# A change to a kernel

A Trainium2 kernel in raw Bass. Each change is traced through the code before it is run; then its result is given, and at the end why.

## The inputs

From the reference program:

~~~python
kernel_name = 'mk_rec_standalone_d1_rec_r8_4a066f'
_drawn_inputs = setup_inputs
def setup_inputs(seed: int=0):
    np.random.seed(seed)
    _w = jnp.asarray
    def _rec_inputs():
        import jax
        import jax.numpy as jnp
        _rk = jax.random.key(seed)
        r_x = -0.000292821 + 1.00034 * jax.random.normal(jax.random.fold_in(_rk, 1), (2048, 1024), jnp.float32)
        r_user_indices = jax.random.randint(jax.random.fold_in(_rk, 2), (2048,), 1, 9999, jnp.int32)
        r_item_indices = jax.random.randint(jax.random.fold_in(_rk, 3), (2048,), 2, 9994, jnp.int32)
        return (r_x, r_user_indices, r_item_indices)
    r_x, r_user_indices, r_item_indices = _rec_inputs()
    def _L0_rec_setup():
        import jax, jax.numpy as jnp
        import numpy as np
        IN_F = 1024
        OUT_F = 1024
        R = 16
        NUM_USERS = 1250
        NUM_ITEMS = 1250
        BATCH = 512
        SCALING = 32.0 / 16.0
        key = jax.random.key(seed)
        ks = jax.random.split(key, 9)
        return {'x': jax.random.normal(ks[0], (BATCH, IN_F), dtype=jnp.float32), 'user_indices': jax.random.randint(ks[1], (BATCH,), 0, NUM_USERS, dtype=jnp.int32), 'item_indices': jax.random.randint(ks[2], (BATCH,), 0, NUM_ITEMS, dtype=jnp.int32), 'W_base': jax.random.normal(ks[3], (OUT_F, IN_F), dtype=jnp.float32) * 0.02, 'b_base': jax.random.normal(ks[4], (OUT_F,), dtype=jnp.float32) * 0.02, 'A': jax.random.normal(ks[5], (R, IN_F), dtype=jnp.float32) * 0.02, 'B_user': jax.random.normal(ks[6], (NUM_USERS, OUT_F, R), dtype=jnp.float32) * 0.02, 'B_item': jax.random.normal(ks[7], (NUM_ITEMS, OUT_F, R), dtype=jnp.float32) * 0.02, 'W_common': jax.random.normal(ks[8], (OUT_F, R), dtype=jnp.float32) * 0.02}
    _L0_rec_all = _L0_rec_setup()
    _L0_rec_in = {k: v for k, v in _L0_rec_all.items() if k in ('W_base', 'b_base', 'A', 'B_user', 'B_item', 'W_common')}
    del _L0_rec_all
    return {'r_x': r_x, 'r_user_indices': r_user_indices, 'r_item_indices': r_item_indices, 'L0_rec_W_base': _L0_rec_in['W_base'], 'L0_rec_b_base': _L0_rec_in['b_base'], 'L0_rec_A': _L0_rec_in['A'], 'L0_rec_B_user': _L0_rec_in['B_user'], 'L0_rec_B_item': _L0_rec_in['B_item'], 'L0_rec_W_common': _L0_rec_in['W_common']}
def setup_inputs(seed=0):
    import zlib
    import numpy as np
    out = dict(_drawn_inputs(seed))
    spreads = {}
    factors = {}
    for name, (base, spread) in spreads.items():
        noise = np.random.default_rng([zlib.crc32(name.encode()), seed]).standard_normal(out[name].shape)
        drawn = base * np.exp(spread * noise) if base else spread * noise
        out[name] = jnp.asarray(drawn.astype(out[name].dtype))
    for name, factor in factors.items():
        out[name] = (out[name] * factor).astype(out[name].dtype)
    return out
~~~

## The kernel

This version passes the check below. Parts that the changes do not touch are left out, as marked.

~~~python
from contextlib import ExitStack
import concourse.bass as bass
from concourse import mybir
P = 128
BATCH, IN_F, OUT_F, R = 2048, 1024, 1024, 16
ROWS = 1250
TABLES = 2
KC = IN_F // P
BANK = 512
HALVES = OUT_F // BANK
TILES = BATCH // P
COLS = TILES * TABLES
UT = 2
UNITS = TILES // UT
US = UT * P
RING = 4
# ... lines 17 to 21 left out
SETS = 5
SINGLE = len(SINGLES)
BROUGHT = SINGLE
SETC = 7
ACC_OF = (0, 1, 2, 0, 1)
ACCS = 3
RB = 2
CHUNKS = R // RB
# ... lines 30 to 33 left out
WHO = 3
PARTS = 3
INFO = 2 * WHO + PARTS * R
MAINS = 3
BLOCKS = 8
# ... lines 39 to 47 stand in the diff
        return [(t, tab) for t in range(t0, t1)]
    ends = [max(t1 for of, t0, t1 in SINGLES if of == tab) for tab in range(TABLES)]
    return [(t, tab) for t in range(TILES) for tab in range(TABLES) if t >= ends[tab]]
BACK = cols_of(BROUGHT)
BACK_RUNS = ((0, 1), (1, len(BACK)))
FIRST_BACK = BACK[0][0]
BACK_TILES = TILES - FIRST_BACK
def brought_of(t):
# ... lines 56 to 61 stand in the diff
    return FIRST[h] if u == 0 else (h * n, (h + 1) * n)
def last_piece(u):
# ... lines 64 to 68 left out
def rec_kernel(nc, idx, x_t, w_t, a_t, bias, common_t, table, out):
    f32, f32r, i32, bf16 = mybir.dt.float32, mybir.dt.float32r, mybir.dt.int32, mybir.dt.bfloat16
    ALU, ACT, AX = mybir.AluOpType, mybir.ActivationFunctionType, mybir.AxisListType
    table_chunks = table.rearrange("n (c k) -> (n c) k", c=CHUNKS)
    ctx = ExitStack()
    with ctx:
        def sb(name, shape, dt=f32):
            return ctx.enter_context(nc.sbuf_tensor(name, shape, dt))
        def two(name, shape):
# ... lines 78 to 80 left out
            at, _ = nc.bump_sbuf(size)
# ... lines 82 to 85 left out
        def sem(name):
            return ctx.enter_context(nc.semaphore(name))
        x_raw, x_lo = two("x_lo", [P, RING, KC, US])
        w_raw, w_lo = two("w_lo", [P, KC, OUT_F])
        x_hi_raw, x_hi = two("x_hi", [P, RING, KC, US])
        acc = sb("acc", [P, ACCS, OUT_F])
        w_hi = sb("w_hi", [P, KC, OUT_F], f32r)
        sums = [acc[:, i, :] for i in ACC_OF]
        done_x = []
        for u, k0 in ((AFTER, 0), (AFTER + 1, KC // 2)):
            done_x.append(x_hi_raw[:, u % RING, :, :].rearrange("p k b -> p (k b)"))
            done_x.append(x_raw[:, u % RING, k0:KC, :].rearrange("p k b -> p (k b)"))
# ... lines 98 to 133 stand in the diff
        onehot = sb("onehot", [P, 2, SETC, P], bf16)
        fetch = sb("fetch", [P, SETS, CHUNKS], i32)
        to_row = sb("to_row", [P, SINGLE], i32)
# ... lines 137 to 143 stand in the diff
        longest = sb("longest", [P, 1])
        longest_i = sb("longest_i", [P, 1], i32)
# ... lines 146 to 150 left out
        over_fetch = sb("over_fetch", [P, TABLES, CHUNKS], i32)
        over_a = over_small[:, 128:128 + TABLES * R].rearrange("p (b r) -> p b r", r=R)
# ... lines 153 to 159 stand in the diff
        parts_ps = ps_b[:, 128 + 2 * WHO:128 + INFO].rearrange("p (h r) -> p h r", r=R)
        idx_loaded, a_loaded = sem("idx_loaded"), sem("a_loaded")
        x0_loaded = [sem(f"x0_loaded{i}") for i in range(len(FIRST))]
        x_loaded = [[sem(f"x_loaded{i}_{h}") for h in range(PIECES)] for i in range(RING)]
        w_loaded = [sem(f"w_loaded{k}") for k in range(KC)]
        w_half_loaded, x_first_hi, w_first_hi = sem("w_half_loaded"), sem("x_first_hi"), sem("w_first_hi")
        last_loaded, left_loaded = sem("last_loaded"), sem("left_loaded")
        gathered = [sem(f"gathered{i}") for i in range(SLOTS)]
        stored = [sem(f"stored{i}") for i in range(2)]
        added, set_written = sem("added"), sem("set_written")
        brought = [sem(f"brought{j}") for j in range(BACK_TILES)]
# ... lines 171 to 177 stand in the diff
        x_lo_done, w_lo_done, a_lo_done, shared_lo = sem("x_lo_done"), sem("w_lo_done"), sem("a_lo_done"), sem("shared_lo")
        common_spread, evacuated = sem("common_spread"), sem("evacuated")
        bank_a_filled, bank_a_taken = sem("bank_a_filled"), sem("bank_a_taken")
        bank_b_filled, bank_b_taken = sem("bank_b_filled"), sem("bank_b_taken")
        dve_step, in_set_ready, onehot_ready = sem("dve_step"), sem("in_set_ready"), sem("onehot_ready")
        a_split_ready, info_ready, low_ready = sem("a_split_ready"), sem("info_ready"), sem("low_ready")
        fetch_ready, back_ready = sem("fetch_ready"), sem("back_ready")
        rows_used, done_x_cleared, longest_ready = sem("rows_used"), sem("done_x_cleared"), sem("longest_ready")
        tile_done = sem("tile_done")
# ... lines 187 to 192 left out
        def turn_a(name):
            return TURNS_A.index(name)
        def turn_b(name):
            return TURNS_B.index(name)
# ... lines 197 to 201 left out
        def _(sp):
            def load_x(u, h):
                if u >= RING:
                    sp.wait_ge(tile_done, UT * (u - RING + 1))
                k0, k1 = piece_of(u, h)
                at, n = (u * KC + k0) * US, (k1 - k0) * US
                done = x0_loaded[h] if u == 0 else x_loaded[u % RING][h]
                sp.dma_start(x_piece(x_raw, u, h), x_t[:, at:at + n].rearrange("p (k b) -> p k b", b=US)).then_inc(done, 16)
            def load_w(k):
# ... lines 211 to 216 stand in the diff
            load_w(1)
            sp.dma_start(idx_i[:, :], idx).then_inc(idx_loaded, 16)
            sp.dma_start(a_raw[:, :, :], a_t).then_inc(a_loaded, 16)
# ... lines 220 to 232 left out
            for block_no, rows_of in enumerate((0, 0, 1, 1, 2, 2, 0, 1)):
                to = last_raw[block_no * R:(block_no + 1) * R, :]
# ... lines 235 to 239 left out
            for q in range(UT * HALVES):
                o = slice(q % HALVES * BANK, (q % HALVES + 1) * BANK)
                sp.dma_start(left_raw[q * LEFT:q * LEFT + R, :], common_t[:, o]).then_inc(left_loaded, 16)
                for bias_row in (BIAS_LO, BIAS_HI):
                    at = q * LEFT + bias_row
# ... lines 245 to 267 left out
        def _(pool):
# ... lines 269 to 272 left out
            pool.affine_select(out=below, in_=ones_f, compare_op=ALU.is_gt, fill=0.0, base=0,
                               pattern=[[1, P]], channel_multiplier=-1).then_inc(consts_ready, 1)
            pool.memset(table_at[:, :, 0:1], 0.0).then_inc(consts_ready, 1)
            pool.memset(table_at[:, :, 1:2], float(ROWS * CHUNKS)).then_inc(consts_ready, 1)
            pool.iota(position[:, :, :], pattern=[[0, SETS], [P, SETC]], base=0, channel_multiplier=1,
                      allow_small_or_imprecise_dtypes=True).then_inc(consts_ready, 1)
            pool.iota(who[:, :, :, 0, 0], pattern=[[0, TILES], [0, TABLES]], base=0, channel_multiplier=1,
                      allow_small_or_imprecise_dtypes=True).then_inc(who_ready, 1)
# ... lines 281 to 292 stand in the diff
            pool.memset(zero[:, :], 0.0).then_inc(cleared, 1)
            pool.wait_ge(cleared, 4)
# ... lines 295 to 375 left out
        def _(act):
            def make_x_hi(u, h):
                if u == 0:
                    act.wait_ge(x0_loaded[h], 16)
                else:
                    act.wait_ge(x_loaded[u % RING][h], 16 * (u // RING + (u % RING > 0)))
                act.activation(x_piece(x_hi, u, h), x_piece(x_raw, u, h), ACT.Copy).then_inc(x_hi_done, 1)
            def make_first_w_hi(o, loaded):
                act.wait_ge(loaded, 16)
                act.activation(w_hi[:, 0, o], w_raw[:, 0, o], ACT.Copy).then_inc(w_hi_done, 1)
            def make_w_hi(k):
# ... lines 387 to 393 stand in the diff
                act.wait_ge(a_rest_ready, u + 1)
                act.activation(a_parts[:, UT * u:UT * (u + 1), 1, :], a_rest[:, :, :], ACT.Copy).then_inc(a_part_done, 1)
            def spread_a(u):
# ... lines 397 to 399 left out
                if u >= 1:
                    act.wait_ge(bank_a_filled, turn_a(f"lt{u - 1}") + 1)
                split = a_split[:, u % 2, :, :].bitcast(f32)
# ... lines 403 to 408 stand in the diff
            def evacuate(n):
# ... lines 410 to 416 stand in the diff
                piece = done_x[n]
                act.activation(piece, zero[:, 0:1].broadcast_to([P, piece.shape[1]]), ACT.Copy).then_inc(done_x_cleared, 1)
            for half, loaded in enumerate((w_half_loaded, w_loaded[0])):
                o = slice(half * BANK, (half + 1) * BANK)
                act.dma_start(w_raw[:, 0, o], w_t[:, 0, o]).then_inc(loaded, 16)
            make_first_w_hi(slice(0, QUARTER), w_half_loaded)
            make_first_w_hi(half_of(1), w_loaded[0])
            make_x_hi(0, 1)
            make_w_hi(1)
# ... lines 426 to 432 stand in the diff
            make_x_hi(0, 4)
            make_x_hi(1, 0)
            make_x_hi(1, 1)
            make_w_hi(5)
            make_w_hi(6)
# ... lines 438 to 456 stand in the diff
            second_part(2)
# ... lines 458 to 463 stand in the diff
            second_part(3)
            spread_a(3)
            make_x_hi(4, 1)
# ... lines 467 to 472 stand in the diff
            second_part(4)
# ... lines 474 to 479 stand in the diff
            evacuate(5)
            copy_low(5)
# ... lines 482 to 487 stand in the diff
            evacuate(7)
            copy_low(6)
# ... lines 490 to 495 stand in the diff
            evacuate(9)
            clear_done_x(0)
# ... lines 498 to 504 left out
        def _(dve):
            steps = [0]
            def link(ins):
                steps[0] += 1
                ins.then_inc(dve_step, 1)
                dve.wait_ge(dve_step, steps[0])
            def make_x_lo(u, h):
                if high_pieces(u, h):
                    dve.wait_ge(x_hi_done, high_pieces(u, h))
                else:
                    dve.wait_ge(x_first_hi, 1)
                dve.tensor_tensor(x_piece(x_lo, u, h), x_piece(x_raw, u, h), x_piece(x_hi, u, h).bitcast(f32),
                                  ALU.subtract).then_inc(x_lo_done, 1)
            def make_first_w_lo(half):
                o = half_of(half)
                dve.wait_ge(w_hi_done, half + 1)
                dve.tensor_tensor(w_lo[:, 0, o], w_raw[:, 0, o], w_hi[:, 0, o].bitcast(f32),
                                  ALU.subtract).then_inc(w_lo_done, 1)
            def make_w_lo(k):
                dve.wait_ge(w_hi_done, k + 2)
                dve.tensor_tensor(w_lo[:, k, :], w_raw[:, k, :], w_hi[:, k, :].bitcast(f32),
                                  ALU.subtract).then_inc(w_lo_done, 1)
            def make_onehot(s):
# ... lines 528 to 534 stand in the diff
                dve.wait_ge(bank_b_filled, turn_b(f"rows{s}") + 1)
                n = SLOTS if s == 0 else 0
                done = dve.tensor_reduce(entry_who[:, s, :], who_ps, axis=AX.X, op=ALU.add)
                done.then_inc(bank_b_taken, 1)
                dve.wait_ge(bank_b_taken, turn_b(f"rows{s}") + 1)
# ... lines 540 to 544 left out
                dve.tensor_scalar(fetch[:, s, n:CHUNKS], chunk_no[:, n:CHUNKS], row_of, None,
                                  ALU.add).then_inc(fetch_ready, 1)
            def take_entries(s):
                dve.wait_ge(bank_b_filled, turn_b(f"ent{s}") + 1)
                dve.tensor_reduce(a_entry[:, s, :], parts_ps.rearrange("p h r -> p r h"),
# ... lines 550 to 568 stand in the diff
                    dve.wait_ge(common_spread, 2 * (u - 1))
                split = a_split[:, u % 2, :, :]
                dve.tensor_copy(split[:, :, 0:R], a_all[:, t0:t1, :]).then_inc(a_split_ready, 1)
                dve.wait_ge(a_split_ready, 2 * u + 1)
                dve.tensor_tensor(split[:, :, R:2 * R], a_all[:, t0:t1, :], split[:, :, 0:R].bitcast(f32),
                                  ALU.subtract).then_inc(a_split_ready, 1)
                dve.wait_ge(a_split_ready, 2 * (u + 1))
                split = split.bitcast(f32)
                def both(mask, n):
                    mask = mask[:, t0 * TABLES:t1 * TABLES].rearrange("p (t b) -> p t b", b=TABLES)
                    return mask.unsqueeze(3).broadcast_to([P, UT, TABLES, n])
                dve.wait_ge(a_part_done, 2 * u + 1)
                dve.tensor_tensor(a_rest[:, :, :], a_all[:, t0:t1, :], a_parts[:, t0:t1, 0, :],
                                  ALU.subtract).then_inc(a_rest_ready, 1)
                if u >= 1:
                    dve.wait_ge(bank_a_filled, turn_a(f"lt{u - 1}") + 1)
                dve.tensor_tensor(low[:, :, 0:4 * R].rearrange("p t (b r) -> p t b r", b=TABLES),
                                  split.unsqueeze(2).broadcast_to([P, UT, TABLES, 2 * R]),
                                  both(last_mask, 2 * R), ALU.mult).then_inc(low_ready, 1)
                dve.tensor_tensor(low[:, :, 6 * R:8 * R].rearrange("p t (b r) -> p t b r", b=TABLES),
                                  split[:, :, 0:R].unsqueeze(2).broadcast_to([P, UT, TABLES, R]),
                                  both(last_mask, R), ALU.mult).then_inc(low_ready, 1)
                dve.wait_ge(a_rest_ready, u + 1)
                dve.wait_ge(a_part_done, 2 * (u + 1))
# ... lines 593 to 599 stand in the diff
                    return dve.tensor_scalar(to, rows_r, a_r, None, ALU.mult)
                return dve.scalar_tensor_tensor(to, rows_r, a_r, to, ALU.mult, ALU.add)
            def row_products(s, chunks):
                to = sums[s]
                for c in chunks:
                    n = s * CHUNKS + c
                    if c == 0 and s >= ACCS:
                        dve.wait_ge(added, 16 * (s - ACCS + 1))
                    dve.wait_ge(gathered[n % SLOTS], 16 * (n // SLOTS + 1))
                    for j in range(RB):
                        r = c * RB + j
                        ins = multiply_rows(to, rows[:, n % SLOTS, j * OUT_F:(j + 1) * OUT_F], a_entry[:, s, r:r + 1], r == 0)
                        if j < RB - 1:
                            link(ins)
                    ins.then_inc(rows_used, 1)
                    dve.wait_ge(rows_used, n + 1)
            def sum_brought(t):
                of = brought_of(t)
# ... lines 618 to 623 stand in the diff
                dve.wait_ge(stored[t % 2], 16 * (t // 2))
                dve.tensor_tensor(out_sb[:, t % 2, o], from_psum, brought_sums[brought_of(t)[0]][:, o],
                                  ALU.add).then_inc(evacuated, 1)
            dve.wait_ge(x0_loaded[0], 16)
            dve.tensor_copy(x_piece(x_hi, 0, 0), x_piece(x_raw, 0, 0)).then_inc(x_first_hi, 1)
# ... lines 629 to 661 left out
            rank, in_all = rank_ps[:, :, 0:SETC], rank_ps[:, :, SETC]
# ... lines 663 to 666 left out
            dve.scalar_tensor_tensor(place[:, :, :], rank, 1.0, spare[:, :, :], ALU.add, ALU.add).then_inc(bank_b_taken, 1)
            dve.wait_ge(bank_b_taken, turn_b("rank") + 1)
            make_onehot(0)
            make_x_lo(0, 3)
# ... lines 671 to 748 stand in the diff
                sum_brought(t)
                if t < TILES - 1:
# ... lines 751 to 796 left out
        def _(pe):
            def wait_x_lo(u):
                pe.wait_ge(x_lo_done, low_pieces(u, last_piece(u)))
            def my_bank_a(name):
                if turn_a(name):
                    pe.wait_ge(bank_a_taken, turn_a(name))
            def my_bank_b(name):
                if turn_b(name):
                    pe.wait_ge(bank_b_taken, turn_b(name))
# ... lines 806 to 808 left out
            def rank_samples():
                pe.wait_ge(consts_ready, CONSTS)
                pe.wait_ge(in_set_ready, SINGLE + len(BACK_RUNS))
                for d in range(SETC, 0, -1):
                    pe.matmul(rank_ps[:, :, d:SETC + 1], ones, in_set[:, :, 0:SETC + 1 - d], start=(d == SETC),
                              stop=False, skip_group_check=True)
                pe.matmul(rank_ps[:, :, 0:SETC], below, in_set[:, :, :], start=False, stop=True,
# ... lines 816 to 826 stand in the diff
                pe.wait_ge(onehot_ready, s + 1)
                my_bank_b(f"rows{s}")
                for c, (t, tab) in enumerate(cols_of(s)):
                    done = pe.matmul(ps_b[:, 128:128 + 2 * WHO], onehot[:, s % 2, c, :],
                                     who[:, t, tab, :, :].rearrange("p w h -> p (w h)"), start=(c == 0),
                                     stop=(c == len(cols_of(s)) - 1))
                done.then_inc(bank_b_filled, 1)
            def pack_entries(s):
# ... lines 835 to 837 left out
                for c, (t, tab) in enumerate(cols_of(s)):
                    done = pe.matmul(ps_b[:, 128 + 2 * WHO:128 + INFO], onehot[:, s % 2, c, :],
# ... lines 840 to 842 left out
            def turn_low(u):
                pe.wait_ge(low_ready, 2 * (u + 1))
                pe.wait_ge(common_spread, 2 * (u + 1))
                my_bank_a(f"lt{u}")
                for j in range(UT):
                    pe.transpose(low_ps[:, j * P:(j + 1) * P], low[:, j, :], ident[:, :])
# ... lines 849 to 868 stand in the diff
                return done
            def first_tiles(k):
                h = [k0 <= k < k1 for k0, k1 in FIRST].index(True)
                o = [slice(half * BANK, (half + 1) * BANK) for half in range(HALVES)]
                x = [slice(j * P, (j + 1) * P) for j in range(UT)]
                if h:
                    pe.wait_ge(x_hi_done, high_pieces(0, h))
                else:
                    pe.wait_ge(x_first_hi, 1)
                for halves in ((0,), (1,)) if k == 0 else ((0, 1),):
                    pe.wait_ge(w_hi_done, halves[0] + 1 if k == 0 else k + 2)
                    if k == 0:
                        pe.wait_ge(w_first_hi, 1)
                    for half in halves:
                        for t in range(UT):
                            pe.matmul(main(t, half), x_hi[:, 0, k, x[t]], w_hi[:, k, o[half]], start=(k == 0), stop=False)
                    pe.wait_ge(x_lo_done, low_pieces(0, h))
                    for t in range(UT):
                        for half in halves:
                            pe.matmul(main(t, half), x_lo[:, 0, k, x[t]], w_hi[:, k, o[half]], start=False, stop=False)
                    pe.wait_ge(w_lo_done, halves[0] + 1 if k == 0 else k + 2)
                    for t in range(UT):
                        for half in halves:
                            pe.matmul(main(t, half), x_hi[:, 0, k, x[t]], w_lo[:, k, o[half]], start=False, stop=False)
            def left_of(u, starts, stop=False, tiles=range(UT)):
# ... lines 894 to 906 stand in the diff
                    done = pe.matmul(main(t, part), low_t[:, u % LOW_RING, j * P:(j + 1) * P],
                                     last_w[:, half_of(part)], start=False, stop=stop)
                return done
            pe.wait_ge(bf_ones_made, 1)
            keep_busy(40)
            for k in range(3):
                first_tiles(k)
            rank_samples()
            first_tiles(3)
            first_tiles(4)
# ... lines 917 to 942 stand in the diff
            base(3, range(0, 2))
            pack_entries(1)
            turn_low(3)
            base(3, range(2, KC)).then_inc(tile_done, 1)
            for u in range(2, UNITS):
                t0, t1 = UT * u, UT * u + 1
# ... lines 949 to 952 left out
                base(t0, range(0, 1))
                if u == 2:
# ... lines 955 to 966 stand in the diff
                    pack_entries(2)
                    base(t0, range(2, 5))
                    pack_rows(3)
# ... lines 970 to 976 stand in the diff
                    base(t0, range(3, 4))
                    turn_low(6)
                    base(t0, range(4, KC)).then_inc(tile_done, 1)
                    base(t1, range(0, 1))
# ... lines 981 to 987 stand in the diff
                    pack_entries(4)
                    base(t0, range(2, KC)).then_inc(tile_done, 1)
                    base(t1, range(0, KC)).then_inc(tile_done, 1)
                elif u == 6:
                    base(t0, range(1, KC)).then_inc(tile_done, 1)
                    base(t1, range(0, KC)).then_inc(tile_done, 1)
# ... lines 994 to 1022 left out
~~~

## The check

Each version is built for the chip and then run in the instruction-level simulator with its race detector on. The run must end, and the outputs must be finite and agree with the reference within bounds. A version can fail by a data race, a semaphore race, a deadlock, NaN or inf, wrong values, a read of memory that it has not written, or a refusal by the build. The simulator fills memory that was never written with NaN and refuses most reads of bytes that still belong to an earlier tile.

## Change 1, to the kernel above

~~~diff
--- before.py
+++ after.py
@@ -39,9 +39,13 @@
 LEFT = 32
 BIAS_LO, BIAS_HI = R, R + 1
 NLT = UT * P + P
-TURNS_A = tuple(f"lt{u}" for u in range(UNITS))
-TURNS_B = ("rank", "rows0", "at0", "at1", "at2", "rows1", "ent0", "at3", "ent1", "rows2", "at4", "at5", "ent2",
-           "rows3", "at6", "ent3", "rows4", "at7", "ent4")
+SIDE = (P - 2 * R) // 2
+MAIN_F = OUT_F - SIDE
+BESIDE = R + SIDE
+TURNS_A = ("at0", "at1", "lt0", "at2", "lt1", "at3", "lt2", "lt3", "at4", "lt4", "at5", "lt5", "at6", "lt6", "at7",
+           "lt7")
+TURNS_B = ("rank", "rows0", "tu0", "tu1", "tu2", "rows1", "ent0", "tu3", "ent1", "rows2", "tu4", "tu5", "ent2",
+           "rows3", "tu6", "ent3", "rows4", "tu7", "ent4")
 def cols_of(s):
     if s < SINGLE:
         tab, t0, t1 = SINGLES[s]
@@ -56,6 +60,8 @@
     return [j for j, (of, tab) in enumerate(BACK) if of == t]
 def half_of(part):
     return slice(part * BANK, (part + 1) * BANK)
+def sides_before(n):
+    return min(n, FIRST_BACK) - UT
 QUARTER = BANK // 2
 def piece_of(u, h):
     n = KC // PIECES
@@ -98,36 +104,31 @@
         brought_sums = [piece[:, at:at + OUT_F] for piece in done_x for at in range(0, piece.shape[1], OUT_F)]
         set_sums = nc.dram_tensor("set_sums", (P, OUT_F), f32).ap()
         rows = sb("rows", [P, SLOTS, CHUNK])
-        a_hl = sb("a_hl", [P, KC, 2 * R], f32r)
+        a_w = sb("a_w", [P, KC, 2, BESIDE], f32r)
         out_sb = sb("out_sb", [P, 2, OUT_F])
         last_raw = out_sb[:, 0, :]
         left_raw = out_sb[:, 1, 0:BANK]
         last_w = sb("last_w", [P, OUT_F], f32r)
         left_w = sb("left_w", [P, BANK], f32r)
-        a_turned = sb("a_turned", [P, UT, 2 * R])
-        a_all = sb("a_all", [P, TILES, R])
+        at_sb = sb("at_sb", [P, US])
+        a_side = sb("a_side", [P, TILES, BESIDE])
+        a_all = a_side[:, :, 0:R]
         a_split = sb("a_split", [P, 2, UT, 2 * R], f32r)
         low = sb("low", [P, UT, BLOCKS * R])
         left = sb("left", [P, UT, 2, LEFT])
         low_t = sb("low_t", [P, LOW_RING, NLT], f32r)
-        idx_i = sb("idx_i", [P, COLS], i32)
         row = sb("row", [P, COLS])
-        wrap = sb("wrap", [P, COLS])
         row_at = sb("row_at", [P, COLS])
         table_at = sb("table_at", [P, TILES, TABLES])
-        in_mask = sb("in_mask", [P, COLS])
         last_mask = sb("last_mask", [P, COLS])
         in_set = sb("in_set", [P, SETS, SETC], bf16)
-        out_set = sb("out_set", [P, SETS, SETC])
-        position = sb("position", [P, SETS, SETC])
         place = sb("place", [P, SETS, SETC])
         total = sb("total", [P, SETS])
         who = sb("who", [P, TILES, TABLES, WHO, 2], bf16)
         a_parts = sb("a_parts", [P, TILES, PARTS, R], bf16)
         a_rest = sb("a_rest", [P, UT, R])
-        row_or_absent = sb("row_or_absent", [P, COLS])
         entry_who = sb("entry_who", [P, SETS, WHO])
-        count = sb("count", [P, US], bf16)
+        count = sb("count", [P, P], bf16)
         ident = sb("ident", [P, P])
         chunk_no = sb("chunk_no", [P, CHUNKS])
         minus, zero = sb("minus", [P, 1]), sb("zero", [P, 1])
@@ -137,7 +138,10 @@
         back = sb("back", [P, len(BACK)], i32)
         a_entry = sb("a_entry", [P, SETS, R])
         ones_f = rows[:, 0, 0:P]
-        spare = rows[:, 3, 0:SETS * SETC].rearrange("p (s j) -> p s j", j=SETC)
+        spare, position, out_set = [rows[:, 3, i * P:i * P + SETS * SETC].rearrange("p (s j) -> p s j", j=SETC)
+                                    for i in range(3)]
+        idx_i, wrap, in_mask, row_or_absent = [rows[:, 3, i * P:i * P + COLS] for i in range(3, 7)]
+        idx_i = idx_i.bitcast(i32)
         ones = rows[:, 2, 0:P // 2].bitcast(bf16)
         below = rows[:, 2, P // 2:P].bitcast(bf16)
         a_raw = rows[:, 1, 0:KC * R].rearrange("p (k r) -> p k r", r=R)
@@ -153,7 +157,8 @@
         main_ps = [pb(f"main_ps{i}", [P, OUT_F]) for i in range(MAINS)]
         ps_a = pb("ps_a", [P, BANK])
         ps_b = pb("ps_b", [P, BANK])
-        at_ps = ps_b[0:2 * R, 0:US]
+        at_ps = ps_a[:, 0:US]
+        turned_ps = ps_b[:, 0:US]
         low_ps = ps_a[:, 0:NLT]
         rank_ps = ps_b[:, 64:64 + SETS * (SETC + 1)].rearrange("p (s j) -> p s j", j=SETC + 1)
         who_ps = ps_b[:, 128:128 + 2 * WHO].rearrange("p (w h) -> p w h", h=2)
@@ -171,7 +176,7 @@
         ones_made, consts_ready, cleared = sem("ones_made"), sem("consts_ready"), sem("cleared")
         CONSTS = 8
         who_ready, rows_known, WHO_STEPS = sem("who_ready"), sem("rows_known"), 6
-        at_turned, a_known = sem("at_turned"), sem("a_known")
+        side_cleared, side_ready, side_added = sem("side_cleared"), sem("side_ready"), sem("side_added")
         a_part_done, a_rest_ready = sem("a_part_done"), sem("a_rest_ready")
         bf_ones_made = sem("bf_ones_made")
         x_hi_done, w_hi_done, a_hi_done, shared_hi = sem("x_hi_done"), sem("w_hi_done"), sem("a_hi_done"), sem("shared_hi")
@@ -211,6 +216,8 @@
                 sp.dma_start(w_raw[:, k, :], w_t[:, k, :]).then_inc(w_loaded[k], 16)
             def store(t):
                 sp.wait_ge(evacuated, t + 1)
+                if UT <= t < FIRST_BACK:
+                    sp.wait_ge(side_added, sides_before(t + 1))
                 sp.dma_start(out[t * P:(t + 1) * P, :], out_sb[:, t % 2, :]).then_inc(stored[t % 2], 16)
             load_x(0, 0)
             load_x(0, 1)
@@ -281,12 +288,13 @@
             pool.iota(who[:, :, :, 0, 1], pattern=[[P, TILES], [0, TABLES]], base=0, channel_multiplier=0,
                       allow_small_or_imprecise_dtypes=True).then_inc(who_ready, 1)
             pool.memset(who[:, :, :, 2, 1], 0.0).then_inc(who_ready, 1)
-            pool.iota(count[:, :], pattern=[[1, US]], base=1, channel_multiplier=0,
+            pool.iota(count[:, :], pattern=[[1, P]], base=1, channel_multiplier=0,
                       allow_small_or_imprecise_dtypes=True).then_inc(consts_ready, 1)
             pool.iota(chunk_no[:, :], pattern=[[1, CHUNKS]], base=0, channel_multiplier=0,
                       allow_small_or_imprecise_dtypes=True).then_inc(consts_ready, 1)
             pool.affine_select(out=ident[:, :], in_=ones_f, compare_op=ALU.is_equal, fill=0.0, base=0,
                                pattern=[[1, P]], channel_multiplier=-1).then_inc(consts_ready, 1)
+            pool.memset(a_w[:, :, :, R:BESIDE].bitcast(f32), 0.0).then_inc(side_cleared, 1)
             pool.memset(left_raw, 0.0).then_inc(cleared, 1)
             pool.memset(left[:, :, :, :], 0.0).then_inc(cleared, 1)
             pool.memset(minus[:, :], 0.0).then_inc(cleared, 1)
@@ -387,7 +395,7 @@
                 act.wait_ge(w_loaded[k], 16)
                 act.activation(w_hi[:, k, :], w_raw[:, k, :], ACT.Copy).then_inc(w_hi_done, 1)
             def first_part(u):
-                act.wait_ge(a_known, u + 1)
+                act.wait_ge(bank_b_taken, turn_b(f"tu{u}") + 1)
                 act.activation(a_parts[:, UT * u:UT * (u + 1), 0, :], a_all[:, UT * u:UT * (u + 1), :],
                                ACT.Copy).then_inc(a_part_done, 1)
             def second_part(u):
@@ -403,6 +411,16 @@
                 act.activation(low[:, :, 4 * R:6 * R], split, ACT.Copy).then_inc(common_spread, 1)
                 act.activation(left[:, :, :, 0:R], split[:, :, 0:R].unsqueeze(2).broadcast_to([P, UT, 2, R]),
                                ACT.Copy).then_inc(common_spread, 1)
+            def copy_at(u):
+                act.wait_ge(bank_a_filled, turn_a(f"at{u}") + 1)
+                if u:
+                    act.wait_ge(bank_b_filled, turn_b(f"tu{u - 1}") + 1)
+                act.activation(at_sb[:, :], at_ps, ACT.Copy).then_inc(bank_a_taken, 1)
+            def put_side():
+                act.wait_ge(bank_a_filled, turn_a("at0") + 1)
+                act.activation(a_w[:, :, 0, R:BESIDE], w_hi[:, :, MAIN_F:OUT_F].bitcast(f32), ACT.Copy).then_inc(side_ready, 1)
+                act.wait_ge(w_lo_done, KC + 1)
+                act.activation(a_w[:, :, 1, R:BESIDE], w_raw[:, :, MAIN_F:OUT_F], ACT.Copy).then_inc(side_ready, 1)
             def copy_low(u):
                 act.wait_ge(bank_a_filled, turn_a(f"lt{u}") + 1)
                 act.activation(low_t[:, u % LOW_RING, :], low_ps, ACT.Copy).then_inc(bank_a_taken, 1)
@@ -410,7 +428,8 @@
                 act.wait_ge(tile_done, n + 1)
                 if n >= 2:
                     act.wait_ge(stored[n % 2], 16 * (n // 2))
-                act.activation(out_sb[:, n % 2, :], main_ps[n % MAINS][:, :], ACT.Copy).then_inc(evacuated, 1)
+                c = OUT_F if n < UT else MAIN_F
+                act.activation(out_sb[:, n % 2, 0:c], main_ps[n % MAINS][:, 0:c], ACT.Copy).then_inc(evacuated, 1)
             def clear_done_x(n):
                 act.wait_ge(cleared, 4)
                 act.wait_ge(tile_done, UT * (AFTER + n // 2 + 1))
@@ -426,7 +445,7 @@
             make_x_hi(0, 2)
             make_w_hi(2)
             act.wait_ge(a_loaded, 16)
-            act.activation(a_hl[:, :, 0:R], a_raw[:, :, :], ACT.Copy, scale=2.0).then_inc(a_hi_done, 1)
+            act.activation(a_w[:, :, 0, 0:R], a_raw[:, :, :], ACT.Copy, scale=2.0).then_inc(a_hi_done, 1)
             make_w_hi(3)
             make_x_hi(0, 3)
             make_w_hi(4)
@@ -438,19 +457,23 @@
             make_x_hi(2, 0)
             make_x_hi(2, 1)
             make_w_hi(7)
+            copy_at(0)
             act.wait_ge(last_loaded, 16 * BLOCKS)
             act.activation(last_w[:, :], last_raw, ACT.Copy).then_inc(shared_hi, 1)
             act.wait_ge(left_loaded, 16 * 3 * UT * HALVES)
             act.activation(left_w[:, :], left_raw, ACT.Copy).then_inc(shared_hi, 1)
+            put_side()
             first_part(0)
             second_part(0)
             spread_a(0)
+            copy_at(1)
+            make_x_hi(3, 0)
+            copy_low(0)
             first_part(1)
-            copy_low(0)
+            make_x_hi(3, 1)
             second_part(1)
             spread_a(1)
-            make_x_hi(3, 0)
-            make_x_hi(3, 1)
+            copy_at(2)
             act.wait_ge(shared_lo, 2)
             evacuate(0)
             first_part(2)
@@ -458,6 +481,7 @@
             evacuate(1)
             copy_low(1)
             spread_a(2)
+            copy_at(3)
             copy_low(2)
             make_x_hi(4, 0)
             first_part(3)
@@ -467,6 +491,7 @@
             evacuate(2)
             copy_low(3)
             evacuate(3)
+            copy_at(4)
             make_x_hi(5, 0)
             make_x_hi(5, 1)
             first_part(4)
@@ -474,6 +499,7 @@
             spread_a(4)
             evacuate(4)
             copy_low(4)
+            copy_at(5)
             first_part(5)
             second_part(5)
             spread_a(5)
@@ -482,6 +508,7 @@
             make_x_hi(6, 0)
             make_x_hi(6, 1)
             evacuate(6)
+            copy_at(6)
             first_part(6)
             second_part(6)
             spread_a(6)
@@ -490,6 +517,7 @@
             make_x_hi(7, 0)
             make_x_hi(7, 1)
             evacuate(8)
+            copy_at(7)
             first_part(7)
             second_part(7)
             spread_a(7)
@@ -528,7 +556,7 @@
                 if s >= 2:
                     dve.wait_ge(bank_b_filled, turn_b(f"ent{s - 2}") + 1)
                 n = len(cols_of(s))
-                dve.tensor_tensor(onehot[:, s % 2, 0:n, :], count[:, 0:P].unsqueeze(1).broadcast_to([P, n, P]),
+                dve.tensor_tensor(onehot[:, s % 2, 0:n, :], count[:, :].unsqueeze(1).broadcast_to([P, n, P]),
                                   place[:, s, 0:n].unsqueeze(2).broadcast_to([P, n, P]),
                                   ALU.is_equal).then_inc(onehot_ready, 1)
             def take_rows(s):
@@ -550,19 +578,16 @@
                                   axis=AX.X, op=ALU.add).then_inc(bank_b_taken, 1)
                 dve.wait_ge(bank_b_taken, turn_b(f"ent{s}") + 1)
                 link(dve.tensor_scalar(a_entry[:, s, :], a_entry[:, s, :], entry_who[:, s, 2:3], None, ALU.mult))
-            def turn_a_values(u):
-                t0, t1 = UT * u, UT * (u + 1)
-                dve.wait_ge(bank_b_filled, turn_b(f"at{u}") + 1)
-                at = at_ps.rearrange("r (t q s) -> r t q s", t=UT, s=2 * R)
-                last = P // (2 * R) - 1
-                for q in range(last + 1):
-                    to = a_turned[q * 2 * R:(q + 1) * 2 * R, :, :]
-                    dve.transpose(out=to, in_=at[:, :, q, :]).then_inc(at_turned if q < last else bank_b_taken, 1)
-                dve.wait_ge(at_turned, last * (u + 1))
-                dve.wait_ge(bank_b_taken, turn_b(f"at{u}") + 1)
-                dve.tensor_tensor(a_all[:, t0:t1, :], a_turned[:, :, 0:R], a_turned[:, :, R:2 * R],
-                                  ALU.add).then_inc(a_known, 1)
-                dve.wait_ge(a_known, u + 1)
+            def take_turned(u):
+                dve.wait_ge(bank_b_filled, turn_b(f"tu{u}") + 1)
+                dve.tensor_reduce(a_side[:, UT * u:UT * (u + 1), :],
+                                  turned_ps.rearrange("p (t h r) -> p t r h", t=UT, h=2),
+                                  axis=AX.X, op=ALU.add).then_inc(bank_b_taken, 1)
+                dve.wait_ge(bank_b_taken, turn_b(f"tu{u}") + 1)
+            def add_side(t):
+                dve.wait_ge(evacuated, t + 1)
+                dve.tensor_tensor(out_sb[:, t % 2, MAIN_F:OUT_F], main_ps[t % MAINS][:, MAIN_F:OUT_F],
+                                  a_side[:, t, R:BESIDE], ALU.add).then_inc(side_added, 1)
             def spread_values(u):
                 t0, t1 = UT * u, UT * (u + 1)
                 if u >= 2:
@@ -593,7 +618,7 @@
                 dve.tensor_tensor(a_parts[:, t0:t1, 2, :], a_rest[:, :, :], a_parts[:, t0:t1, 1, :],
                                   ALU.subtract).then_inc(info_ready, 1)
             def take_a(u):
-                turn_a_values(u)
+                take_turned(u)
                 spread_values(u)
             def multiply_rows(to, rows_r, a_r, start):
                 if start:
@@ -618,6 +643,8 @@
                 dve.wait_ge(brought[t - FIRST_BACK], 16 * len(of))
                 for j in of[1:]:
                     link(dve.tensor_tensor(brought_sums[of[0]], brought_sums[of[0]], brought_sums[j], ALU.add))
+                beside = brought_sums[of[0]][:, MAIN_F:OUT_F]
+                link(dve.tensor_tensor(beside, beside, a_side[:, t, R:BESIDE], ALU.add))
             def evacuate_with_sums(t, from_psum, o, turn):
                 dve.wait_ge(tile_done, turn + 1)
                 dve.wait_ge(evacuated, turn)
@@ -671,78 +698,90 @@
             make_w_lo(4)
             make_x_lo(0, 4)
             dve.wait_ge(a_hi_done, 1)
-            dve.scalar_tensor_tensor(a_hl[:, :, R:2 * R], a_raw[:, :, :], 2.0, a_hl[:, :, 0:R].bitcast(f32),
+            dve.scalar_tensor_tensor(a_w[:, :, 1, 0:R], a_raw[:, :, :], 2.0, a_w[:, :, 0, 0:R].bitcast(f32),
                                      ALU.mult, ALU.subtract).then_inc(a_lo_done, 1)
             make_w_lo(5)
             take_rows(0)
+            make_w_lo(6)
             make_x_lo(1, 0)
-            make_w_lo(6)
-            make_onehot(1)
+            make_w_lo(7)
             make_x_lo(1, 1)
-            turn_a_values(0)
-            make_x_lo(2, 0)
-            spread_values(0)
-            make_w_lo(7)
-            make_x_lo(2, 1)
-            turn_a_values(1)
             dve.wait_ge(shared_hi, 1)
             dve.tensor_tensor(last_w[6 * R:8 * R, :], last_raw[6 * R:8 * R, :], last_w[6 * R:8 * R, :].bitcast(f32),
                               ALU.subtract).then_inc(shared_lo, 1)
+            take_turned(0)
+            make_x_lo(2, 0)
+            spread_values(0)
             dve.wait_ge(shared_hi, 2)
             dve.wait_ge(cleared, 10)
             dve.scalar_tensor_tensor(left_w[:, :], left_w[:, :].bitcast(f32), minus[:, 0:1], left_raw,
                                      ALU.mult, ALU.add).then_inc(shared_lo, 1)
+            make_x_lo(2, 1)
+            make_onehot(1)
+            take_turned(1)
+            make_x_lo(3, 0)
             spread_values(1)
-            turn_a_values(2)
-            make_x_lo(3, 0)
+            make_x_lo(3, 1)
+            take_turned(2)
             spread_values(2)
             take_rows(1)
-            make_x_lo(3, 1)
             take_entries(0)
             row_products(0, range(0, 2))
+            make_onehot(2)
             take_a(3)
-            make_onehot(2)
             dve.tensor_scalar(back[:, :], place[:, BROUGHT, 0:len(BACK)], -1.0, None, ALU.add).then_inc(back_ready, 1)
             row_products(0, range(2, 4))
             take_entries(1)
             make_x_lo(4, 0)
             row_products(0, range(4, 5))
+            add_side(2)
             make_x_lo(4, 1)
             row_products(0, range(5, 7))
             take_rows(2)
+            add_side(3)
             row_products(0, range(7, CHUNKS))
-            row_products(1, range(0, 2))
+            row_products(1, range(0, 1))
             take_a(4)
+            row_products(1, range(1, 2))
             make_x_lo(5, 0)
             make_x_lo(5, 1)
-            row_products(1, range(2, 5))
+            row_products(1, range(2, 3))
+            add_side(4)
+            row_products(1, range(3, 4))
             make_onehot(3)
             take_a(5)
-            row_products(1, range(5, 7))
+            row_products(1, range(4, 7))
             take_entries(2)
+            add_side(5)
             row_products(1, range(7, CHUNKS))
             row_products(2, range(0, 1))
             make_x_lo(6, 0)
             row_products(2, range(1, 2))
             make_x_lo(6, 1)
             take_rows(3)
+            add_side(6)
             row_products(2, range(2, 4))
+            take_a(6)
             make_onehot(4)
-            row_products(2, range(4, 5))
-            take_a(6)
-            row_products(2, range(5, 7))
+            row_products(2, range(4, 7))
             take_entries(3)
             row_products(2, range(7, CHUNKS))
+            add_side(7)
             make_x_lo(7, 0)
             row_products(3, range(0, 1))
             make_x_lo(7, 1)
             take_rows(4)
-            row_products(3, range(1, 3))
+            add_side(8)
+            row_products(3, range(1, 2))
             take_a(7)
-            row_products(3, range(3, 6))
+            row_products(3, range(2, 6))
             take_entries(4)
+            add_side(9)
             row_products(3, range(6, CHUNKS))
-            row_products(4, range(0, CHUNKS))
+            add_side(10)
+            row_products(4, range(0, 5))
+            add_side(11)
+            row_products(4, range(5, CHUNKS))
             link(dve.tensor_reduce(longest[:, :], total[:, :], axis=AX.X, op=ALU.max))
             dve.tensor_copy(longest_i[:, :], longest[:, :]).then_inc(longest_ready, 1)
             for t in range(FIRST_BACK, TILES):
@@ -816,11 +855,24 @@
                           skip_group_check=True).then_inc(bank_b_filled, 1)
             def rank_a(u):
                 wait_x_lo(u)
-                my_bank_b(f"at{u}")
+                if u:
+                    pe.wait_ge(side_ready, 2)
+                my_bank_a(f"at{u}")
+                both = a_w.rearrange("p k h r -> p k (h r)")
                 for k in range(KC):
-                    pe.matmul(at_ps, a_hl[:, k, :], x_hi[:, u % RING, k, :], start=(k == 0), stop=False)
-                    done = pe.matmul(at_ps[0:R, :], a_hl[:, k, 0:R], x_lo[:, u % RING, k, :], start=False,
+                    if k:
+                        pe.matmul(at_ps[0:BESIDE, :], a_w[:, k, 0, :], x_lo[:, u % RING, k, :], start=False, stop=False)
+                    done = pe.matmul(at_ps, both[:, k, :], x_hi[:, u % RING, k, :], start=(k == 0),
                                      stop=(k == KC - 1))
+                    if k == 0:
+                        pe.matmul(at_ps[0:BESIDE, :], a_w[:, k, 0, :], x_lo[:, u % RING, k, :], start=False, stop=False)
+                done.then_inc(bank_a_filled, 1)
+            def turn_at(u):
+                pe.wait_ge(bank_a_taken, turn_a(f"at{u}") + 1)
+                my_bank_b(f"tu{u}")
+                for j in range(UT):
+                    t = slice(j * P, (j + 1) * P)
+                    done = pe.transpose(turned_ps[:, t], at_sb[:, t], ident[:, :])
                 done.then_inc(bank_b_filled, 1)
             def pack_rows(s):
                 pe.wait_ge(who_ready, WHO_STEPS)
@@ -849,20 +901,24 @@
                 done = pe.transpose(low_ps[:, UT * P:NLT], left[:, :, :, :].rearrange("p t c r -> p (t c r)"),
                                     ident[:, :])
                 done.then_inc(bank_a_filled, 1)
+            def wait_main(t):
+                if t >= MAINS:
+                    pe.wait_ge(evacuated, t - MAINS + 1)
+                    if UT <= t - MAINS < FIRST_BACK:
+                        pe.wait_ge(side_added, sides_before(t - MAINS + 1))
             def main(t, half):
                 return main_ps[t % MAINS][:, half * BANK:(half + 1) * BANK]
             def base_step(t, part, k, start=False, stop=False):
                 u, j = divmod(t, UT)
-                x, o = slice(j * P, (j + 1) * P), half_of(part)
-                to = main(t, part)
+                x, o = slice(j * P, (j + 1) * P), slice(part * BANK, BANK if part == 0 else MAIN_F)
+                to = main_ps[t % MAINS][:, o]
                 pe.matmul(to, x_hi[:, u % RING, k, x], w_hi[:, k, o], start=start, stop=False)
                 pe.matmul(to, x_hi[:, u % RING, k, x], w_lo[:, k, o], start=False, stop=False)
                 return pe.matmul(to, x_lo[:, u % RING, k, x], w_hi[:, k, o], start=False, stop=stop)
             def base(t, ks, start=False, parts=range(HALVES), stop=True):
                 if 0 in ks:
                     wait_x_lo(t // UT)
-                    if t >= MAINS:
-                        pe.wait_ge(evacuated, t - MAINS + 1)
+                    wait_main(t)
                 for k in ks:
                     for part in parts:
                         done = base_step(t, part, k, start and k == 0, stop and k == KC - 1)
@@ -894,13 +950,12 @@
                 pe.wait_ge(shared_lo, 2)
                 pe.wait_ge(bank_a_taken, turn_a(f"lt{u}") + 1)
                 for j in tiles:
-                    if UT * u + j >= MAINS:
-                        pe.wait_ge(evacuated, UT * u + j - MAINS + 1)
+                    wait_main(UT * u + j)
                 for j in tiles:
                     for half in range(HALVES):
                         q = slice((j * HALVES + half) * LEFT, (j * HALVES + half + 1) * LEFT)
                         pe.matmul(main(UT * u + j, half), low_t[q, u % LOW_RING, UT * P:NLT], left_w[q, :],
-                                  start=starts[j], stop=stop)
+                                  start=starts[j], stop=stop, skip_group_check=(UT * u + j == UT))
             def last_of(t, stop=False):
                 u, j = divmod(t, UT)
                 for part in range(HALVES):
@@ -917,26 +972,33 @@
             pack_rows(0)
             first_tiles(5)
             pe.wait_ge(a_lo_done, 1)
+            pe.wait_ge(side_cleared, 1)
             rank_a(0)
             first_tiles(6)
+            turn_at(0)
+            first_tiles(7)
             rank_a(1)
-            first_tiles(7)
+            base(2, range(0, 1), start=True)
+            turn_at(1)
             turn_low(0)
-            base(2, range(0, 1), start=True)
+            base(2, range(1, 2))
             rank_a(2)
             left_of(0, (False, False))
             last_of(0, stop=True).then_inc(tile_done, 1)
             last_of(1, stop=True).then_inc(tile_done, 1)
+            turn_at(2)
+            base(2, range(2, 3))
+            pack_rows(1)
             turn_low(1)
-            base(2, range(1, 2))
-            pack_rows(1)
-            base(2, range(2, 3))
+            base(2, range(3, 4))
             pack_entries(0)
-            base(2, range(3, 4))
-            turn_low(2)
             base(2, range(4, 5))
             rank_a(3)
-            base(2, range(5, KC), stop=False)
+            base(2, range(5, 6))
+            turn_low(2)
+            base(2, range(6, 7))
+            turn_at(3)
+            base(2, range(7, KC), stop=False)
             left_of(1, (False, True))
             last_of(2, stop=True).then_inc(tile_done, 1)
             last_of(3)
@@ -955,12 +1017,16 @@
                     pack_rows(2)
                     base(t0, range(1, 3))
                     rank_a(4)
-                    base(t0, range(3, KC)).then_inc(tile_done, 1)
+                    base(t0, range(3, 5))
+                    turn_at(4)
+                    base(t0, range(5, KC)).then_inc(tile_done, 1)
                     base(t1, range(0, 2))
                     turn_low(4)
                     base(t1, range(2, 4))
                     rank_a(5)
-                    base(t1, range(4, KC)).then_inc(tile_done, 1)
+                    base(t1, range(4, 6))
+                    turn_at(5)
+                    base(t1, range(6, KC)).then_inc(tile_done, 1)
                 elif u == 3:
                     base(t0, range(1, 2))
                     turn_low(5)
@@ -970,7 +1036,9 @@
                     base(t0, range(5, KC)).then_inc(tile_done, 1)
                     base(t1, range(0, 4))
                     rank_a(6)
-                    base(t1, range(4, KC)).then_inc(tile_done, 1)
+                    base(t1, range(4, 6))
+                    turn_at(6)
+                    base(t1, range(6, KC)).then_inc(tile_done, 1)
                 elif u == 4:
                     base(t0, range(1, 3))
                     pack_entries(3)
@@ -981,7 +1049,9 @@
                     pack_rows(4)
                     base(t1, range(1, 4))
                     rank_a(7)
-                    base(t1, range(4, KC)).then_inc(tile_done, 1)
+                    base(t1, range(4, 6))
+                    turn_at(7)
+                    base(t1, range(6, KC)).then_inc(tile_done, 1)
                 elif u == 5:
                     base(t0, range(1, 2))
                     turn_low(7)
~~~

### Trace

1. The diff, in order.
 - Constants: SIDE=(128-32)/2=48, MAIN_F=976, BESIDE=64. TURNS_A now mixes `at` and `lt`; TURNS_B has `tu` for `at`.
 - Buffers: `a_w` replaces `a_hl`; `at_sb` and `a_side` are new; `position`, `out_set`, `idx_i`, `wrap`, `in_mask` and `row_or_absent` move into `rows[:, 3, ...]`; `count` shrinks.
 - PSUM: `at_ps` moves to `ps_a`; `turned_ps` is in `ps_b`.
 - Semaphores: `side_cleared`, `side_ready`, `side_added` replace `at_turned`, `a_known`.
 - SP: `store` also waits for `side_added`. Pool: memset of the `a_w` sides.
 - ACT: `copy_at`, `put_side`, a narrower `evacuate`, a new order.
 - DVE: `take_turned`, `add_side`, an added sum in `sum_brought`, a new order.
 - PE: `rank_a` is 128 wide, `turn_at`, `wait_main`, a `base_step` that stops at column 976, a group-check skip for tile 2.

2. Shapes. `a_w` is [128, 8, 2, 64], so `both[:, k, :]` has 128 columns: hi A (16), hi side (48), lo A (16), lo side (48). `at_ps` is [128, 256] fp32, 1 KiB, inside one bank. The x_lo matmuls go to partitions 0-63. For k=0 the full matmul with start comes first; for k=7 the full one with stop comes last. After the transpose, `"p (t h r) -> p t r h"` with t=2, h=2, r=64 covers 256 columns, and the sum over h gives hi·hi + hi·lo + lo·hi. The arithmetic is right.

3. Are columns 976-1023 complete? Tiles 0 and 1 use full-width `first_tiles` and `c = OUT_F`. Tiles from 2 on get left and last terms there from `left_of`/`last_of`, and the base term from `a_side[:, t, R:BESIDE]`. For tile 2, `base(2, range(0, 1), start=True)` writes bank columns 0-463. By the Trainium skill's PSUM page, start clears the bits of the whole bank, so `left_of` without start overwrites columns 464-511 and `last_of` accumulates. Tile 3 starts with `left_of(1, (False, True))`, which is full width. How the group check treats the later `last_of(2)`, which has no skip, is not shown and is left open.

4. Bank A turns. PE: at0, at1, lt0, at2, lt1, at3, lt2, lt3, at4, lt4, at5, lt5, at6, lt6, at7, lt7, equal to TURNS_A. ACT takes them in the same order. Bank B: PE issues tu0, tu1, tu2, rows1, ent0, tu3, ent1, rows2, tu4, tu5, with tu6 after rows3 and tu7 after rows4. DVE takes in that order. Counts agree: tu0 is index 2 and waits for `bank_b_taken` 2.

5. Can the new order deadlock at the start? PE `rank_a(1)` waits `side_ready` 2; ACT's second copy waits `w_lo_done` 9; DVE issues `make_w_lo(7)` before `take_turned(0)` and after `take_rows(0)`, whose PE half precedes `rank_a(0)`. ACT has issued `make_w_hi(7)` before `copy_at(0)`. `turn_at(1)` needs `copy_at(1)`, which follows `spread_a(0)`; that needs `take_turned(0)` and `spread_values(0)`. Then `evacuate(0)` needs `left_of(0)`, after `rank_a(2)`, whose x_lo(2) is issued before `take_turned(1)`. This chain ends.

6. Middle and last trips. Tile 5 waits `evacuated` 3 and `side_added` 1; `add_side(2)` precedes `take_rows(2)`, so `pack_rows(2)` cannot be held in a cycle. Tile 9 waits `side_added` 5, given by `add_side(6)`, before `take_a(6)`. Tile 11 waits `side_added` 7, given by `add_side(8)`, before `take_entries(4)`. `evacuate(9)` waits store 7, which waits `add_side(7)`, ahead of `take_rows(4)`. No cycle.

7. `at_sb`: `copy_at(u)` waits `bank_b_filled` of tu{u-1}, so the old transposes have read it; PE waits `bank_a_taken`. `out_sb` side columns: `add_side(t)` waits `evacuated` t+1, and ACT waited for the previous store. `store` waits for both writers. `wait_main` protects the PSUM read of `add_side`. These close.

8. The `rows[:, 3, ...]` aliases. `spare` already lived in slot 3. The readers of `in_mask` and `row_or_absent` and the first gather into slot 3 are in lines left out, so nothing is concluded. `at_ps` and `low_ps` overlap, but the turns of step 4 order them.

9. `put_side`, writes. It overwrites the zeros after `bank_a_filled` of at0, and PE waited `side_cleared` before reading, so the memset and `rank_a(0)` are ordered before it. The second copy reads `w_raw`, which shares bytes with `w_lo`, after `w_lo_done` 9 (two halves of k=0 plus k=1..7), so all lo values are complete.

10. `put_side`, first copy: it reads `w_hi[:, :, MAIN_F:OUT_F]` for all k from 0 to 7. The writers are ACT's own `make_w_hi(k)`, for k=0 `make_first_w_hi`, with `w_hi_done` k+2. What orders k=6 (value 8) and k=7 (value 9) before the read? The only wait added is `bank_a_filled` ≥ 1. PE fills it in `rank_a(0)`, issued after `first_tiles(5)`, which waits `w_hi_done` 7. So it covers k=0..5 only. `first_tiles(6)` and `first_tiles(7)` come later. The `w_lo_done` wait, which would cover k=7 through DVE's `w_hi_done` 9, stands after this read.

11. Do the instructions between them help? Between `make_w_hi(7)` and the read stand `copy_at(0)`, the `last_w` copy and the `left_w` copy, with waits on `last_loaded` and `left_loaded`, both raised by DMA. None waits on `w_hi_done` or on a semaphore that ACT itself raised. What SP waits on before those DMAs is partly left out. The Trainium skill's VectorE page says that a same-engine read after write is not made safe by queue order, a ScalarE case included; it also says one intervening DVE op removed the stale read there, so silicon may well read right data. The race detector asks for an ordering. The kernel orders such pairs explicitly even with work between: `dve.wait_ge(a_rest_ready, u + 1)` stands after two multiplies that do not touch `a_rest`. No printed line orders this pair.

12. Remaining: `take_turned` and `add_side` each have one PSUM tensor input, which is legal. `sum_brought` links its extra add. `first_part` waits `bank_b_taken` of its own tu.

13. Weighing. Turns, counts, columns and waits close, apart from the read of `w_hi[:, 6:8, 976:1024]` by `put_side`'s first copy, unordered with ACT's own `make_w_hi(6)` and `make_w_hi(7)`. That is the earliest suspect and would be reported as a data race if ACT's queue order does not count as completion order. Open points are the group check on tile 2 and the unseen slot 3 guard. The forecast is a data race, with real doubt over how strictly same-engine pairs three instructions apart are judged.

Verdict before the run: it fails with a data race (chance of passing: 45 in 100).

### Result

The version read memory that it had not written, or went out of bounds.

~~~text
RuntimeError: Attempt to read data for sbuf tensor w_lo_raw_51 (id: 8) accessed memory that's potentially conflicting with
  - w_lo_52 (line 89, 
~~~

## Trying a fix

The message refuses a read through `w_lo_raw` because its bytes conflict with `w_lo`; it is cut after line 89 and does not name the instruction. `w_raw, w_lo = two("w_lo", ...)` gives two tensors over one storage. `make_first_w_lo` and `make_w_lo` read `w_raw` and write the differences as `w_lo`, which then owns the bytes. The second copy of `put_side`, new in the change, waits for all KC + 1 = 9 writes and then reads `w_raw[:, :, MAIN_F:OUT_F]`. Step 9 settled its timing, not its name. It has to read `w_lo`, bitcast to `f32` like the `w_hi` read above it. No other printed read takes `w_raw` after `w_lo`. The first copy's unordered read of k = 6 and 7 (step 10) is mended by placing the existing wait before both copies.

~~~diff
--- before.py
+++ after.py
@@ -419,7 +419,7 @@
             def put_side():
                 act.wait_ge(bank_a_filled, turn_a("at0") + 1)
+                act.wait_ge(w_lo_done, KC + 1)
                 act.activation(a_w[:, :, 0, R:BESIDE], w_hi[:, :, MAIN_F:OUT_F].bitcast(f32), ACT.Copy).then_inc(side_ready, 1)
-                act.wait_ge(w_lo_done, KC + 1)
-                act.activation(a_w[:, :, 1, R:BESIDE], w_raw[:, :, MAIN_F:OUT_F], ACT.Copy).then_inc(side_ready, 1)
+                act.activation(a_w[:, :, 1, R:BESIDE], w_lo[:, :, MAIN_F:OUT_F].bitcast(f32), ACT.Copy).then_inc(side_ready, 1)
             def copy_low(u):
                 act.wait_ge(bank_a_filled, turn_a(f"lt{u}") + 1)
~~~

The second copy now reads the tensor that last wrote those bytes, with the same shape and values. `w_lo_done` 9 follows DVE's wait for `w_hi_done` 9, so it orders both copies after every write of `w_hi`. DVE reaches `make_w_lo(7)` without needing anything ACT issues after `put_side`, so the earlier wait closes no cycle. Left open are tile 2's group check and the slot 3 aliases in lines left out; either could surface as a second fault. Chance of passing: 77 in 100.

The patched version stopped with an error in the simulator.

~~~text
RuntimeError: I-1947: start=False matmul into main_ps2 outside an open accumulation group in that PSUM bank (none started, already stopped, or the data belongs to another group): missing start=True?
~~~

### A second try, on top of the first

The first fault is gone; another that it hid now shows. A `start=False` matmul into `main_ps2` meets no open group. Tile 2 is the first tile there (2 % 3 = 2). `base(2, range(0, 1), start=True)` opens its second bank only over columns 512 to 975, because of the change's narrower `base_step`. `left_of(1, (False, True))` then writes columns 512 to 1023 with its check skipped, and `last_of(2, stop=True)` adds to all of them without a skip, so columns 976 to 1023 never had a start. Tile 3 starts full width. The tiles after it likely do so too, in lines left out. One cure is a full-width start of tile 2 and, with it, its base term there; so it joins tiles 0 and 1, and the skip goes.

~~~diff
--- before.py
+++ after.py
@@ -62,5 +62,5 @@
     return slice(part * BANK, (part + 1) * BANK)
 def sides_before(n):
-    return min(n, FIRST_BACK) - UT
+    return min(n, FIRST_BACK) - UT - 1
 QUARTER = BANK // 2
 def piece_of(u, h):
@@ -217,5 +217,5 @@
             def store(t):
                 sp.wait_ge(evacuated, t + 1)
-                if UT <= t < FIRST_BACK:
+                if UT < t < FIRST_BACK:
                     sp.wait_ge(side_added, sides_before(t + 1))
                 sp.dma_start(out[t * P:(t + 1) * P, :], out_sb[:, t % 2, :]).then_inc(stored[t % 2], 16)
@@ -429,5 +429,5 @@
                 if n >= 2:
                     act.wait_ge(stored[n % 2], 16 * (n // 2))
-                c = OUT_F if n < UT else MAIN_F
+                c = OUT_F if n <= UT else MAIN_F
                 act.activation(out_sb[:, n % 2, 0:c], main_ps[n % MAINS][:, 0:c], ACT.Copy).then_inc(evacuated, 1)
             def clear_done_x(n):
@@ -735,5 +735,4 @@
             make_x_lo(4, 0)
             row_products(0, range(4, 5))
-            add_side(2)
             make_x_lo(4, 1)
             row_products(0, range(5, 7))
@@ -905,5 +904,5 @@
                 if t >= MAINS:
                     pe.wait_ge(evacuated, t - MAINS + 1)
-                    if UT <= t - MAINS < FIRST_BACK:
+                    if UT < t - MAINS < FIRST_BACK:
                         pe.wait_ge(side_added, sides_before(t - MAINS + 1))
             def main(t, half):
@@ -911,5 +910,5 @@
             def base_step(t, part, k, start=False, stop=False):
                 u, j = divmod(t, UT)
-                x, o = slice(j * P, (j + 1) * P), slice(part * BANK, BANK if part == 0 else MAIN_F)
+                x, o = slice(j * P, (j + 1) * P), slice(part * BANK, BANK if part == 0 else OUT_F if t <= UT else MAIN_F)
                 to = main_ps[t % MAINS][:, o]
                 pe.matmul(to, x_hi[:, u % RING, k, x], w_hi[:, k, o], start=start, stop=False)
@@ -956,5 +955,5 @@
                         q = slice((j * HALVES + half) * LEFT, (j * HALVES + half + 1) * LEFT)
                         pe.matmul(main(UT * u + j, half), low_t[q, u % LOW_RING, UT * P:NLT], left_w[q, :],
-                                  start=starts[j], stop=stop, skip_group_check=(UT * u + j == UT))
+                                  start=starts[j], stop=stop)
             def last_of(t, stop=False):
                 u, j = divmod(t, UT)
~~~

Every matmul of tile 2 now covers columns that its start opened, and ACT evacuates all 1024, so no side is added twice. `add_side(3)` becomes the first count: `store(3)` and tile 6 wait for 1, `store(2)` and tile 5 for `evacuated` 3 alone. The later tiles keep the side path. Risk remains in the unseen starts of those tiles, in side columns that the stopping matmul does not cover, and in the slot 3 aliases. Chance of passing: 77 in 100.

The patched version passed the check.

The run confirms that the patched version passes; it was not run on a chip. Both refusals are cured: the copy reads the tensor that wrote the bytes, and tile 2's starts cover all its columns. Given up are tile 2's part in the side saving, whose sums in `a_side[:, 2, R:BESIDE]` nothing printed now reads, and the first side copy's overlap with the `w_lo` writes. No run tested the moved wait alone.

## Why change 1 failed

The first rule comes from the message together with the check's stated refusal of bytes that belong to another tile: a finished write does not make the bytes readable under the other name. Before the change, no printed line read `w_raw` after `w_lo` had overwritten it.

The second rule is the simulator's: a matmul without start or skip that adds to its columns needs an open group that holds them, and a group-check skip on one matmul did not provide that for the next. The message names the tensor and gives the matmul only as I-1947; that it is `last_of(2)` is read from the code. Before the change, `half_of(part)` gave tile 2's first matmuls the full width.

A chip has only addresses, and the wait orders the writes, so for that access only the checker objects (not run). By step 3's account of the start, the same holds for tile 2: the chip would overwrite at `left_of` and add at `last_of`.

The trace in hindsight. Step 9 went wrong. It closed on "all lo values are complete", as if finished writes to shared bytes made any name readable. The printed code around the copy keeps to one name at a time: `make_w_lo` reads `w_raw` only before it writes `w_lo`, and the PE reads of the lo values, as in `base_step`, use `w_lo`. Step 13 repeated the slip when it listed this read neither as a suspect nor as an open point.

Step 3 had the second fault in hand: it named the later `last_of(2)`, without a skip, and left the group check open. Step 13 carried it as an open point, and the first try's run settled it as a refusal.

Steps 10, 11 and 13 made the unordered first copy of `w_hi` the forecast. No message names `w_hi`. The patched version does not have it: `w_lo_done` 9 now stands before that copy, and DVE reaches it only after `w_hi_done` 9. The turn orders of step 4 hold.

To carry over. When a change adds a read of a buffer that has two names over the same bytes, check which name wrote those bytes last before the read; a semaphore that proves the write finished does not make the other name readable in this simulator. When it narrows the matmul that starts a group, check that every later matmul without start that the group check covers adds only to columns that the open group holds, as this simulator demands.
